# A change to a kernel

A Trainium2 kernel in raw Bass. Each change is traced through the code before it is run; then its result is given, and at the end why.

## The inputs

The reference program's inputs, by name, type and shape:

~~~text
x: float32 [4, 512, 256]
ctx_1024: float32 [4, 512, 256]
mask_Bx1xS2_ik0: int32 [4, 1, 512]
mask_BxSxS2_ik0: int32 [4, 512, 512]
L0_attn_Wq: float32 [256, 256]
L0_attn_bq: float32 [256]
L0_attn_Wk: float32 [256, 256]
L0_attn_bk: float32 [256]
L0_attn_Wv: float32 [256, 256]
L0_attn_bv: float32 [256]
L0_xattn_Wq: float32 [256, 256]
L0_xattn_bq: float32 [256]
L0_xattn_Wk: float32 [256, 256]
L0_xattn_bk: float32 [256]
L0_xattn_Wv: float32 [256, 256]
L0_xattn_bv: float32 [256]
L0_ffn_Wr: float32 [256, 8]
L0_ffn_br: float32 [8]
L0_ffn_W1: float32 [8, 256, 512]
L0_ffn_b1: float32 [8, 512]
L0_ffn_W2: float32 [8, 512, 256]
L0_ffn_b2: float32 [8, 256]
L1_attn_Wq: float32 [256, 256]
L1_attn_Wk: float32 [256, 256]
L1_attn_Wv: float32 [256, 256]
L1_attn_Wo: float32 [256, 256]
L1_xattn_Wq: float32 [256, 256]
L1_xattn_bq: float32 [256]
L1_xattn_Wk: float32 [256, 256]
L1_xattn_bk: float32 [256]
L1_xattn_Wv: float32 [256, 256]
L1_xattn_bv: float32 [256]
L1_xattn_Wo: float32 [256, 256]
L1_xattn_bo: float32 [256]
L1_ffn_Wqkv: float32 [6, 256, 3072]
L1_ffn_q_scale: float32 [6, 64]
L1_ffn_k_scale: float32 [6, 64]
L1_ffn_Wo: float32 [6, 1024, 256]
L1_ffn_ln_g: float32 [6, 256]
L1_ffn_ln_b: float32 [6, 256]
L1_ffn_W1: float32 [6, 256, 1364]
L1_ffn_b1: float32 [6, 1364]
L1_ffn_W2: float32 [6, 682, 256]
L1_ffn_b2: float32 [6, 256]
~~~

## The kernel

This version passes the check below. Parts that the changes do not touch are left out, as marked.

~~~python
from contextlib import ExitStack, contextmanager
import concourse.bass as bass
from concourse import mybir
P = 128
F32 = mybir.dt.float32
ALU = mybir.AluOpType
ACT = mybir.ActivationFunctionType
AX = mybir.AxisListType
PSUM_BANKS = 8
BANK = 512
LOWEST = -3.0e38
LN_EPS = 1e-5
MASKED = -1.0e30
class Psum:
    def __init__(self, shared, first=0, previous=None, single=False):
        self.first, self.previous, self.single = first, previous, single
        self.tensor, self.filled, self.drained = shared["psum"], shared["filled"], shared["drained"]
        self.earlier = shared["contents"]
        self.bank, self.number, self.per = {}, {}, [0] * PSUM_BANKS
    def fill(self, key, bank):
        assert key not in self.bank, key
        self.bank[key], self.number[key] = bank, self.per[bank] + 1
        self.per[bank] += 1
    def finish(self, shared, iterations):
        shared["contents"] = [n + iterations * m for n, m in zip(self.earlier, self.per)]
    def ap(self, key):
        return self.tensor[:, self.bank[key], :]
    def sem_filled(self, key):
        return self.filled[self.bank[key]]
    def sem_drained(self, key):
        return self.drained[self.bank[key]]
    def start(self, key, it):
        b = self.bank[key]
        return it * self.per[b] + (self.earlier[b] - self.first * self.per[b])
    def before(self, key, it):
        return self.start(key, it) + (self.number[key] - 1)
    def last_time(self, key, it):
        assert self.earlier[self.bank[key]] + self.number[key] > self.per[self.bank[key]]
        return self.start(key, it) + (self.number[key] - self.per[self.bank[key]])
    def count(self, key, it):
        return self.start(key, it) + self.number[key]
    def in_last_body(self, key, it):
        if key not in self.previous.bank:
            return None
        b = self.previous.bank[key]
        if self.single:
            return self.previous.count(key, it - 1)
        assert b == self.bank[key]
        assert self.per[b] - self.number[key] == self.previous.per[b] - self.previous.number[key]
        return self.count(key, it - 1)
class MlpStageWeights:
    PARTS = (0, 4, 2, 1, 3, 5)
    def __init__(self, nc, ctx, shared, w, tabs):
        L, D, QKV = w["Wqkv"].shape
        INNER, HID, TB, DH = QKV // 3, w["W2"].shape[1], 4, 64
        KC, OC, HC = D // P, INNER // P, -(-HID // P)
        HREM = HID - (HC - 1) * P
        def sb(name, shape):
            return ctx.enter_context(nc.sbuf_tensor("f_" + name, shape, F32, side="right"))
        def sem(name):
            return shared["sems"].enter_context(nc.semaphore("f_" + name))
# ... lines 62 to 79 left out
    def load_first(self, sp):
        sp.dma_start(self.rope[:], self.tabs["rope"]).then_inc(self.consts, 16)
        band, W = self.tabs["band"], P // 2
        sp.dma_start(self.band[0:W, :, 0:W], band[0:W, :, P:P + W]).then_inc(self.consts, 16)
        sp.dma_start(self.band[0:W, :, W:P], band[0:W, :, W:P]).then_inc(self.consts, 16)
        sp.dma_start(self.band[W:P], band[W:P, :, P:2 * P]).then_inc(self.consts, 16)
        self.load_scales(sp, 0)
        for i in self.PARTS:
            self.load_part(sp, 0, i)
        self.load_wo(sp, 0)
    def place_mlp(self, nc, ctx):
        _, KC, _ = self.wqkv.shape
        D = self.wo.shape[2]
        self.w1 = ctx.enter_context(nc.sbuf_tensor("f_w1", [P, KC, (2 * self.HC - 1) * P], F32))
        self.w2 = ctx.enter_context(nc.sbuf_tensor("f_w2", [P, self.HC, D], F32))
    def load_scales(self, sp, l):
        for i, name in enumerate(("q_scale", "q_swap", "k_scale", "k_swap")):
            sp.dma_start(self.qks[:, i, :], self.source[name][l].partition_broadcast(P)).then_inc(self.qks_landed, 16)
    def load_part(self, sp, l, i):
        cols = slice(i * self.HALF, (i + 1) * self.HALF)
        sp.dma_start(self.wqkv[:, :, cols], self.source["Wqkv"][l].rearrange("(c p) n -> p c n", p=P)[:, :, cols]
                     ).then_inc(self.qkv_landed[i], 16)
    def load_wo(self, sp, l):
        sp.dma_start(self.wo[:], self.source["Wo"][l].rearrange("(c p) n -> p c n", p=P)).then_inc(self.wo_landed, 16)
    def load_w1(self, sp, l):
        w = self.source
        source, full, W = w["W1"][l].rearrange("(c p) n -> p c n", p=P), (self.HC - 1) * P, P // 2
# ... lines 107 to 116 left out
    def load_w2(self, sp, l):
        w, full = self.source, (self.HC - 1) * P
        sp.dma_start(self.w2[:, 0:self.HC - 1, :],
                     w["W2"][l][0:full].rearrange("(c p) n -> p c n", p=P)).then_inc(self.w2_landed, 16)
        for row in (0, P // 2):
            sp.dma_start(self.w2[row:row + self.HREM, self.HC - 1, :], w["W2"][l][full:self.HID]
                         ).then_inc(self.w2_landed, 16)
            sp.dma_start(self.w2[row + self.HREM:row + self.HREM + 1, self.HC - 1, :],
                         w["b2"][l].partition_broadcast(1)).then_inc(self.w2_landed, 16)
def stage_l1_ffn(nc, shared, weights, before, out):
    ident, x_all = shared["ident"], shared["x"]
    w = weights.source
    L, D, QKV = w["Wqkv"].shape
    INNER = QKV // 3
    HID = w["W2"].shape[1]
    H, DH = 16, 64
    WINDOW = W = 64
    TB = 4
    NB = x_all.shape[1] // TB
    KC = D // P
    OC = INNER // P
    HC = -(-HID // P)
    HREM = HID - (HC - 1) * P
    HALF = INNER // 2
    G = H // 4
    QK_SCALE = 8.0
    PARTS = weights.PARTS
    with ExitStack() as ctx:
        def sb(name, shape):
            return ctx.enter_context(nc.sbuf_tensor("f_" + name, shape, F32))
        def sem(name):
            return shared["sems"].enter_context(nc.semaphore("f_" + name))
# ... lines 149 to 161 left out
        qT = sb("qT", [P, H // 2, P])
        kT = sb("kT", [P, H // 2, TB * P])
# ... lines 164 to 185 left out
        saved = sem("saved")
        tab_ready = sem("tab_ready")
        sq_ready = sem("sq_ready")
        rot_ready = sem("rot_ready")
        rope_done = sem("rope_done")
        ss_ready = sem("ss_ready")
        ssm_ready = sem("ssm_ready")
        rn_ready = sem("rn_ready")
        qk_ready = sem("qk_ready")
        nb_ready = sem("nb_ready")
        exp_ready = sem("exp_ready")
        rs_ready = sem("rs_ready")
        prob_ready = sem("prob_ready")
        part_weights, qks_weights, wo_weights = weights.qkv_landed, weights.qks_landed, weights.wo_landed
        w1_weights, w2_weights = weights.w1_landed, weights.w2_landed
        xs_ready = sem("xs_ready")
        stat_ready = sem("stat_ready")
        mv_ready = sem("mv_ready")
        eps_ready = sem("eps_ready")
# ... lines 205 to 217 left out
        N = G * TB
        NQ = 4 * TB
        ITS = L * NB
        ORDER = {0: 0, 2: 1, 1: 2, 3: 3}
        def heads(ap):
            return ap.rearrange("p (h d) -> p h d", d=DH)
        def body():
            def of(m):
                return -1 if m < 0 else 0
            for n in range(N):
                t, g = divmod(n, G)
                ahead, nxt = ((t + 2) % TB, int(t >= 2)), ((t + 1) % TB, int(t == TB - 1))
                def project(i):
                    return ("qkv", ahead[1], ahead[0], i)
                def rotate(i):
                    return ("rot", ahead[1], ahead[0], i)
                if n == N - 1:
                    yield ("f1b", -1)
                yield ("s", 0, n)
                yield ("pt", of(n - 2), n - 2)
                yield ("r", of(n - 1), n - 1)
                if g == 0:
                    yield from [("tr", 0, t, 1, n), project(0), ("tr", 0, t, 3, n), project(4)]
                elif g == 1:
                    yield from [("norm", nxt[1], nxt[0]), rotate(0), project(2)]
                    if n == 9:
                        yield ("xnt", -1, 0)
                    yield project(1)
                elif g == 2:
                    yield from [("tr", nxt[1], nxt[0], 0, n), rotate(2), rotate(1), project(3),
                                ("tr", nxt[1], nxt[0], 2, n)]
                else:
                    yield from [rotate(3), ("pow", ahead[1], ahead[0]), project(5)]
                yield from {
                    1: [("f2", -2, 0), ("f2", -2, 1)], 3: [("wo", -1, 3)],
                    4: [("tab", 1, 0)], 5: [("f2", -2, 2), ("f2", -2, 3)], 6: [("sum", -2)],
                    7: [("xt", 1, 0), ("wo", 0, 0), ("xt", 1, 1), ("ln", -1)], 8: [("end", -2), ("xn", -1)], 9: [("xnt", -1, 1)],
                    10: [("f1g", -1, 0), ("f1g", -1, 1)], 11: [("f1a", -1, 0), ("f1a", -1, 1), ("wo", 0, 1)],
                    12: [("tab", 1, 1), ("f1g", -1, 2), ("f1g", -1, 3)], 13: [("f1a", -1, 2), ("f1a", -1, 3)],
                    14: [("f1g", -1, 4), ("f1p", -1)],
                    15: [("f1a", -1, 4), ("wo", 0, 2)]}.get(n, ())
                yield ("e", 0, n)
                yield ("pv", of(n - 3), n - 3)
        full = list(body())
        banks, ring = {}, {"p": 0, "t": 0}
        for step in full:
            kind = step[0]
            if kind in ("xt", "xnt", "tr", "pt"):
                banks[step] = 2 + ring["t"] % 2
                ring["t"] += 1
            elif kind == "s":
                for i in range(2):
                    banks[step + (i,)] = 4 + i
            elif kind == "pv" and step[2] % 2 == 0:
                banks[("o",) + step[1:]] = 7
            elif kind in ("qkv", "wo", "f2", "f1g", "f1a", "f1p"):
                banks[step] = (0, 1, 6)[ring["p"] % 3]
                ring["p"] += 1
        def present(step, it):
            j = it + step[1]
            return 0 <= j < ITS and (step[0] not in ("sum", "end") or j >= ITS - NB)
        phases, ps = [], None
        for first, end in ((it, it + 1) for it in range(-1, ITS + 2)):
            ps = Psum(shared, first, ps, True)
            steps = [step for step in full if present(step, first)]
            for key, bank in banks.items():
# ... lines 284 to 287 left out
        def wait_filled(eng, ps, key, it):
            eng.wait_ge(ps.sem_filled(key), ps.count(key, it))
        def wait_drained(eng, ps, key, it):
            eng.wait_ge(ps.sem_drained(key), ps.count(key, it))
        def wait_drained_in_last_body(eng, ps, key, it):
            n = ps.in_last_body(key, it)
            if n is not None:
                eng.wait_ge(shared["drained"][ps.previous.bank[key]], n)
        def out_key(m):
            return ("o", -1 if m < 0 else 0, m - m % 2)
        def tile(it, t):
            return it % NB * TB + t
        def key_blocks(ap, t, half):
            blocks = ap.rearrange("p (k j) -> p k j", j=W)
            if half:
                return blocks[:, 2 * t:2 * t + 2, :]
            if t:
                return blocks[:, 2 * t - 1:2 * t + 1, :][:, ::-1, :]
            return blocks[:, 0:2 * TB:2 * TB - 1, :]
# ... lines 307 to 309 left out
        def _(sp):
            def announce(landed, each_load, l):
                sp.wait_ge(landed, (l * NB + 1) * each_load)
                sp.sem_inc(landed, (NB - 1) * each_load)
            def copy_near(ps, it, off, t):
                wait_drained(sp, ps, ("qkv", off, t, 5), it)
                sp.dma_start(v_near[0:W, t, :], v[0:W, t, :]).then_inc(near_ready[t], 16)
                if t + 1 < TB:
                    sp.dma_start(v_near[W:P, t + 1, :], v[W:P, t, :]).then_inc(near_ready[t + 1], 16)
            def shift(ps, it, b):
                at = (b - 1) % NB * TB
                wait_drained(sp, ps, ("wo", -1, TB - 1), it)
                sp.dma_start(xs[1:P, :, :], x_all[0:P - 1, at:at + TB, P:D]).then_inc(xs_ready, 16)
                sp.dma_start(xs[0:1, 1:TB, :], x_all[P - 1:P, at:at + TB - 1, P:D]).then_inc(xs_ready, 16)
            def load_old(n):
                if n:
                    sp.wait_ge(old_added, n)
                sp.dma_start(entering[:], before[:, n * TB:(n + 1) * TB, :]).then_inc(old_landed, 16)
            def one_body(ps, it, b, l, loads):
                def has(step):
                    return step[0] in [s[0] for s in full] and any(s == step for s in steps)
# ... lines 331 to 385 left out
        def _(pe):
            def transposes(key, it, parts):
                pe.wait_ge(ps.sem_drained(key), ps.before(key, it))
                for n, (slot, src) in enumerate(parts):
                    mm = nc.tensor.transpose(ps.ap(key)[:, slot * P:(slot + 1) * P], src, ident[:])
                mm.then_inc(ps.sem_filled(key), 1)
            pe.wait_ge(pads, 1)
            for steps, ps, it, _ in phases:
                for step in steps:
# ... lines 395 to 410 left out
                                                  start=c == 0, stop=c == KC - 1)
                        mm.then_inc(ps.sem_filled(step), 1)
                    elif kind == "tr":
                        t, i = step[2:4]
                        if i < 2:
                            pe.wait_ge(rope_done, (it + off) * NQ + 4 * t + ORDER[i] + 1)
                        else:
                            pe.wait_ge(qk_ready, (it + off) * 2 * TB + 2 * t + i - 1)
                        transposes(step, it, [(n, raw[:, (4 * t + i) % 8, n * P:(n + 1) * P]) for n in range(4)])
                    elif kind == "s":
                        t, g = divmod(step[2], G)
                        if g == 0:
                            for i in (0, 2):
                                if t:
                                    wait_drained(pe, ps, ("tr", 0, t, i, step[2] - 2), it)
                                else:
                                    wait_drained_in_last_body(pe, ps, ("tr", 1, t, i, N - 2), it)
                        if g == 2:
                            for i in (1, 3):
                                wait_drained(pe, ps, ("tr", 0, t, i, step[2] - 2), it)
                        for i in range(2):
                            key = step + (i,)
                            pe.wait_ge(ps.sem_drained(key), ps.before(key, it))
                        for n in range(2):
                            for half in range(2):
                                for i in range(2):
                                    key = step + (i,)
                                    rows = slice(i * DH, (i + 1) * DH)
                                    asks = slice(half * W, (half + 1) * W)
                                    mm = nc.tensor.matmul(ps.ap(key)[asks, n * P:(n + 1) * P],
                                                          qT[rows, 2 * g + n, asks],
                                                          key_blocks(kT[rows, 2 * g + n, :], t, half),
                                                          start=True, stop=True)
                                    if n == half == 1:
                                        mm.then_inc(ps.sem_filled(key), 1)
                    elif kind == "pt":
                        m = step[2]
                        pe.wait_ge(prob_ready, it * N + m + 1)
                        transposes(step, it, [(n, prob[:, (4 * m + n) % 16, :]) for n in range(4)])
                    elif kind == "pv":
                        m = step[2]
                        t, g = divmod(m % N, G)
                        if m % 2 == 0:
                            pe.wait_ge(ps.sem_drained(out_key(m)), ps.before(out_key(m), it))
                        if g == 0:
                            pe.wait_ge(near_ready[t], (it + off + 1) * (32 if t else 16))
                        if m >= -2:
                            wait_drained(pe, ps, ("pt", off, m), it)
                            out = ps.ap(out_key(m))
                        else:
                            wait_drained_in_last_body(pe, ps, ("pt", 0, m + N), it)
                            out = ps.previous.ap(out_key(m + N))
                        for i in range(2):
                            pair = 2 * g + i
                            for half in range(2):
                                for n in range(2):
                                    h = 2 * pair + n
                                    at = (2 * i + n) * P + half * W
                                    mm = nc.tensor.matmul(
                                        out[n * DH:(n + 1) * DH,
                                            pair % 4 * P + half * W:pair % 4 * P + (half + 1) * W],
                                        (v if half else v_near)[:, t, h * DH:(h + 1) * DH],
                                        pT[:, m % 2, at:at + W],
                                        start=True, stop=True, skip_group_check=True)
                        if m % 2 == 1:
                            mm.then_inc(shared["filled"][7], 1)
# ... lines 477 to 531 left out
        def evacuate_probs(eng, copy, ps, step, it):
            wait_filled(eng, ps, step, it)
            copy(pT[:, step[2] % 2, :], ps.ap(step)).then_inc(ps.sem_drained(step), 1)
        @block.scalar
        def _(act):
            act.wait_ge(pads, 1)
            for steps, ps, it, _ in phases:
                for step in steps:
# ... lines 540 to 553 left out
                    elif kind == "tr":
# ... lines 555 to 557 left out
                        n = 4 * (i % 2)
                        dst = qT[:, n:n + 4, :] if i < 2 else kT[:, n:n + 4, t * P:(t + 1) * P]
                        nc.scalar.copy(dst, src).then_inc(ps.sem_drained(step), 1)
                    elif kind == "e":
# ... lines 562 to 566 left out
                            ex = nc.scalar.activation(pr, pr, ACT.Exp, bias=nb[:, t % 2, h:h + 1],
                                                      scale=rq8[:, t, h:h + 1],
                                                      accum_out=sums[:, t % 2, h:h + 1])
                        ex.then_inc(exp_ready, 1)
                    elif kind == "pt" and step[2] % 2 == 0:
                        evacuate_probs(act, nc.scalar.copy, ps, step, it)
                    elif kind == "pv" and step[2] % 2 == 1:
                        m = step[2]
                        g = m % G
                        if m >= -2:
                            out, n = ps.ap(out_key(m)), ps.count(out_key(m), it)
                        else:
                            out, n = ps.previous.ap(out_key(m + N)), ps.in_last_body(out_key(m + N), it)
                        act.wait_ge(shared["filled"][7], n)
                        nc.scalar.copy(oT[:, 4 * (g // 2):4 * (g // 2) + 4, :],
                                       out.rearrange("p (n q) -> p n q", q=P)).then_inc(shared["drained"][7], 1)
                    elif kind == "xnt":
                        c = step[2]
                        if c == 0:
                            act.wait_ge(w1_weights, (it + off + 1) * 128)
                        wait_filled(act, ps, step, it)
                        nc.scalar.activation(xnT[:, c, :], ps.ap(step), ACT.Identity, bias=ln_b[:, c:c + 1],
# ... lines 589 to 599 left out
        def _(dve):
            def evac(out, in_):
                return nc.vector.tensor_copy(out, in_)
# ... lines 603 to 613 left out
            for steps, ps, it, _ in phases:
                for step in steps:
# ... lines 616 to 642 left out
                    elif kind == "norm":
# ... lines 644 to 646 left out
                        for i in range(2, 4):
                            dve.wait_ge(rope_done, (it + off) * NQ + 4 * t + ORDER[i] + 1)
                            k = heads(raw[:, (4 * t + i) % 8, :])
                            norm = rn[:, t % 2, 8 * i:8 * i + 8].unsqueeze(2).broadcast_to([P, 8, DH])
                            nc.vector.tensor_tensor(k, k, norm, ALU.mult).then_inc(qk_ready, 1)
                    elif kind == "s":
                        n = step[2]
                        t, g = divmod(n, G)
                        if n >= 2:
                            old = ("pt", -1 if n < 4 else 0, n - 4)
                            if old in ps.bank:
                                wait_filled(dve, ps, old, it)
                        else:
                            old = ("pt", 0, N + n - 4)
                            seen = ps.in_last_body(old, it)
                            if seen is not None:
                                dve.wait_ge(shared["filled"][ps.previous.bank[old]], seen)
                        for i in range(2):
                            key = step + (i,)
                            wait_filled(dve, ps, key, it)
                            for j in range(2):
                                h = 4 * g + 2 * j + i
                                red = nc.vector.tensor_tensor_reduce(
                                    prob[:, (4 * n + 2 * j + i) % 16, :],
                                    ps.ap(key)[:, j * P:(j + 1) * P],
                                    band[:, min(t, 1), :], 1.0, LOWEST, ALU.add, ALU.max,
                                    mx[:, t % 2, h:h + 1])
                            red.then_inc(ps.sem_drained(key), 1)
                        for i in range(2):
                            wait_drained(dve, ps, step + (i,), it)
                        nc.vector.scalar_tensor_tensor(
                            out=nb[:, t % 2, 4 * g:4 * g + 4], in0=mx[:, t % 2, 4 * g:4 * g + 4], scalar=-1.0,
                            in1=rq8[:, t, 4 * g:4 * g + 4], op0=ALU.mult, op1=ALU.mult).then_inc(nb_ready, 1)
                    elif kind == "pt" and step[2] % 2 == 1:
                        evacuate_probs(dve, evac, ps, step, it)
                    elif kind == "r":
                        m = step[2]
                        t, g = divmod(m % N, G)
                        dve.wait_ge(exp_ready, it * N + m + 1)
# ... lines 686 to 810 left out
def stage_wide(nc, shared, w_self, w_cross, rope, load_later):
    ident, x_all = shared["ident"], shared["x"]
    D = x_all.shape[2]
    TB = 4
    NB = x_all.shape[1] // TB
    S = TB * P
    KC = D // P
    BODIES = 2 * NB
    SCALE = (128.0 ** -0.5, float(D) ** -0.5)
    with ExitStack() as ctx:
        def sb(name, shape, dt=F32):
            return ctx.enter_context(nc.sbuf_tensor(f"w_{name}", shape, dt))
        def sem(name):
            return shared["sems"].enter_context(nc.semaphore(f"w_{name}"))
        xT = sb("xT", [P, KC, S])
        srcT = sb("srcT", [P, KC, S])
        qT = sb("qT", [P, 2, KC, S])
        kT = sb("kT", [P, 2, KC, S])
# ... lines 829 to 858 left out
        def body():
            early = {0: [("xt", 1, 0), ("xt", 1, 1)], 1: [("q", 1, 1)], 2: [("k", 1, 1)], 3: [("v", 1, 1)]}
            late = {0: [("q", 1, 0)], 1: [("k", 1, 0)], 2: [("v", 1, 0)], 3: []}
            for n in range(TB):
                off = -1 if n == 0 else 0
                yield from [("s", 0, n), ("max", 0, n), ("pt", off, n - 1), ("e", 0, n), *early[n],
                            ("pv", off, n - 1), *late[n]]
                if n == 1:
                    yield from [("ln", -1), ("bias", 1)]
                if n == 2:
                    yield ("norm", -1)
                if n == 3:
                    yield ("mask", 1)
        full = list(body())
        banks, ring = {}, 0
        for step in full:
# ... lines 875 to 884 left out
        def cross(j):
            return j >= NB
        def present(step, it):
            j = it + step[1]
            return 0 <= j < BODIES and (cross(j) or step[0] != "mask")
        phases, ps = [], None
        for it in range(-1, BODIES + 1):
# ... lines 892 to 898 left out
        def tile(j, t):
            return j % NB * TB + t
        def wait_filled(eng, ps, key, it):
            eng.wait_ge(ps.sem_filled(key), ps.count(key, it))
        def wait_drained(eng, ps, key, it):
            eng.wait_ge(ps.sem_drained(key), ps.count(key, it))
        def wait_filled_in_last_body(eng, ps, key, it):
            n = ps.in_last_body(key, it)
            if n is not None:
                eng.wait_ge(shared["filled"][banks[key]], n)
        def wait_drained_in_last_body(eng, ps, key, it):
            n = ps.in_last_body(key, it)
            if n is not None:
                eng.wait_ge(shared["drained"][banks[key]], n)
        def wait_filled_two_ago(eng, ps, kind, n, it):
            if n >= 1:
                key = (kind, -1 if n == 1 else 0, n - 2)
                if key in ps.bank:
                    wait_filled(eng, ps, key, it)
            else:
                wait_filled_in_last_body(eng, ps, (kind, 0, TB - 2), it)
        def wait_probs(eng, ps, it, n):
            if cross(it - (n < 0)):
                eng.wait_ge(exp_ready, (it - NB) * TB + n + 1)
            elif n < 0:
                wait_drained_in_last_body(eng, ps, ("s", 0, TB - 1), it)
            else:
                wait_drained(eng, ps, ("s", 0, n), it)
        block = ctx.enter_context(nc.Block())
        @block.sync
        def _(sp):
            def load_source(b):
                sp.dma_start(srcT[:], w_cross["ctxT"][b].rearrange("(c p) s -> p c s", p=P)).then_inc(src_ready, 16)
                sp.dma_start(mask_int[:], w_cross["mask"][b].partition_broadcast(P)).then_inc(mask_landed, 16)
            load_later(sp, load_source)
            for b in range(1, NB):
                _, ps, it = phases[NB + b - 1]
                wait_filled(sp, ps, ("v", 1, 1), it)
                sp.wait_ge(keep_ready, b)
                load_source(b)
        @block.tensor
        def _(pe):
            def empty(key, it):
                pe.wait_ge(ps.sem_drained(key), ps.before(key, it))
            for steps, ps, it in phases:
                for step in steps:
# ... lines 945 to 974 left out
                            mm = nc.tensor.matmul(ps.ap(step), w["W" + kind][:, c, e * P:(e + 1) * P],
                                                  (xT if kind == "q" else src)[:, c, :],
                                                  start=c == 0, stop=c == KC - 1)
# ... lines 978 to 1008 left out
                    elif kind == "pv":
                        n = step[2]
                        if n == 0:
                            for i in range(2):
                                wait_drained_in_last_body(pe, ps, ("v", 1, i), it)
                        wait_drained(pe, ps, ("pt", off, n), it)
                        empty(step, it)
                        for k in range(TB):
# ... lines 1017 to 1020 left out
        def _(act):
            for steps, ps, it in phases:
                for step in steps:
# ... lines 1024 to 1037 left out
                    elif kind == "e":
# ... lines 1039 to 1045 left out
                        else:
                            wait_filled_two_ago(act, ps, "pt", t, it)
                            nc.scalar.activation(prob[:, t % 2, :], ps.ap(("s", 0, t)), ACT.Exp, bias=bias,
                                                 scale=SCALE[0], accum_out=total
                                                 ).then_inc(ps.sem_drained(("s", 0, t)), 1)
                    elif kind == "pt":
                        n = step[2]
                        if n >= 0:
                            wait_filled_two_ago(act, ps, "pv", n, it)
                        else:
                            wait_filled_in_last_body(act, ps, ("pv", 0, TB - 3), it)
                        wait_filled(act, ps, step, it)
                        nc.scalar.copy(pT[:, n % 2, :], ps.ap(step)).then_inc(ps.sem_drained(step), 1)
        @block.vector
        def _(dve):
# ... lines 1061 to 1075 left out
            for steps, ps, it in phases:
                for step in steps:
# ... lines 1078 to 1106 left out
                    elif kind == "max":
# ... lines 1108 to 1110 left out
                        if cross(j):
                            wait_filled_two_ago(dve, ps, "pt", t, it)
                            wait_filled(dve, ps, key, it)
                            nc.vector.scalar_tensor_tensor(out=prob[:, t % 2, :], in0=ps.ap(key), scalar=SCALE[1],
# ... lines 1115 to 1117 left out
                            nc.vector.tensor_tensor_reduce(prob[:, t % 2, :], prob[:, t % 2, :], add_mask[:, t, :], 1.0,
                                                           LOWEST, ALU.add, ALU.max,
                                                           mx[:, at:at + 1]).then_inc(mx_ready, 1)
                        else:
                            wait_filled(dve, ps, key, it)
                            nc.vector.reduce_max(mx[:, at:at + 1], ps.ap(key), AX.X).then_inc(mx_ready, 1)
                        dve.wait_ge(mx_ready, j * TB + t + 1)
                        nc.vector.tensor_scalar(nb[:, at:at + 1], mx[:, at:at + 1], -1.0 if cross(j) else -SCALE[0],
                                                None, ALU.mult).then_inc(nb_ready, 1)
                    elif kind == "pv":
# ... lines 1128 to 1130 left out
                        wait_probs(dve, ps, it, n)
                        nc.vector.reciprocal(rs[:, at:at + 1], sums[:, at:at + 1]).then_inc(rs_ready, 1)
                        if t == 0:
                            dve.wait_ge(biased, j + 1)
# ... lines 1135 to 1139 left out
                    elif kind == "ln":
                        for t in range(TB):
                            if t == TB - 1:
                                wait_drained(dve, ps, ("pv", -1, -1), it)
                            else:
                                wait_drained_in_last_body(dve, ps, ("pv", 0, t), it)
                            ins = nc.vector.bn_stats(stat[:, t, :], x_all[:, tile(j, t), :])
                        ins.then_inc(stat_ready, 1)
# ... lines 1148 to 1179 left out
def stage_moe(nc, shared, w, rows, expert_rows):
    ident, x_all = shared["ident"], shared["x"]
    T, D = x_all.shape[1:]
    TB = 4
    NB = T // TB
    S = TB * P
    KC = D // P
    E = w["Wr"].shape[2]
    HID = w["W1"].shape[3]
    HC = HID // P
    TOP_K = 2
    J = T * TOP_K + E - 1
    JW = J + 1
    RING, YRING = 8, 4
    WHOLE = 12582912.0
    I32 = mybir.dt.int32
    with ExitStack() as ctx:
        def sb(name, shape, dt=F32):
            return ctx.enter_context(nc.sbuf_tensor(f"m_{name}", shape, dt))
        def sem(name):
            return shared["sems"].enter_context(nc.semaphore(f"m_{name}"))
# ... lines 1201 to 1210 left out
        earlier = sb("earlier", [P, P])
# ... lines 1212 to 1264 left out
        ps = Psum(shared, 0, None, True)
# ... lines 1266 to 1276 left out
        def wait_filled(eng, key):
            eng.wait_ge(ps.sem_filled(key), ps.count(key, 0))
        def wait_drained(eng, key):
            eng.wait_ge(ps.sem_drained(key), ps.count(key, 0))
        def wait_empty(eng, key):
            eng.wait_ge(ps.sem_drained(key), ps.before(key, 0))
        def wait_y_saved(eng, j):
            for i in range(YRING):
                eng.wait_ge(y_saved[i], 16 * len(range(i, j, YRING)))
        block = ctx.enter_context(nc.Block())
        @block.sync
        def _(sp):
            sp.dma_start(rows.rearrange("(t p) d -> p t d", p=P), x_all[:]).then_inc(rows_saved, 16)
            for j in range(J):
                sp.wait_ge(y_ready, j + 1)
                sp.dma_start(expert_rows[j * P:(j + 1) * P, :], y[:, j % YRING, :]).then_inc(y_saved[j % YRING], 16)
        @block.tensor
        def _(pe):
            def route(b):
                for c in range(KC):
                    wait_drained(pe, ("xt", b, c))
                if b == 0:
                    wait_empty(pe, "route")
                for t in range(TB):
                    at = (b * TB + t) * E
                    for c in range(KC):
                        mm = nc.tensor.matmul(ps.ap("route")[:, at:at + E], xT[:, b % 2, c, t * P:(t + 1) * P],
                                              w["Wr"][:, c, :], start=c == 0, stop=c == KC - 1)
                if b == NB - 1:
                    mm.then_inc(ps.sem_filled("route"), 1)
            def turn(j):
                key = ("tr", j)
                pe.wait_ge(landed[j % RING], (j // RING + 1) * 16)
                wait_empty(pe, key)
                for c in range(KC):
                    mm = nc.tensor.transpose(ps.ap(key)[:, c * P:(c + 1) * P], got[:, j % RING, c * P:(c + 1) * P], ident[:])
                mm.then_inc(ps.sem_filled(key), 1)
# ... lines 1314 to 1332 left out
            mm.then_inc(ps.sem_filled("before"), 1)
# ... lines 1334 to 1398 left out
        def _(dve):
            done = [0]
            def chained(ins):
                done[0] += 1
                ins.then_inc(routed, 1)
                dve.wait_ge(routed, done[0])
            def copy_W1(j):
                e = nc.vector.value_load(expert_int[0:1, j:j + 1], min_val=0, max_val=E - 1)
                nc.vector.tensor_copy(W1[:, j % 2], w["W1"][:, bass.ds(e, 1)].rearrange("p e c m -> p (e c) m")
                                      ).then_inc(W1_ready, 1)
# ... lines 1409 to 1438 left out
            chained(nc.vector.tensor_scalar(tiles_up[:], ps.ap("before")[:, T * E:(T + 1) * E], 1.0 / P,
                                            (P / 2 - 0.5) / P, ALU.mult, ALU.add))
            chained(nc.vector.tensor_scalar(tiles_up[:], tiles_up[:], WHOLE, None, ALU.add))
            chained(nc.vector.tensor_scalar(tiles[:], tiles_up[:], -WHOLE, None, ALU.add))
            chained(nc.vector.tensor_tensor(ahead[:], w["before"][:], tiles[:].unsqueeze(1).broadcast_to([P, E, E]),
                                            ALU.mult))
# ... lines 1445 to 1448 left out
                op0=ALU.mult, op1=ALU.add).then_inc(ps.sem_drained("before"), 1)
# ... lines 1450 to 1500 left out
            for b in range(NB):
                for t in range(TB):
                    x = x_all[:, b * TB + t, :]
                    for k in range(TOP_K):
                        at = J + n
                        dve.wait_ge(landed[at % RING], (at // RING + 1) * 16)
                        if k:
                            dve.wait_ge(summed, n)
# ... lines 1509 to 1528 left out
        def _(pool):
# ... lines 1530 to 1542 left out
            for b in range(NB):
                for t in range(TB):
                    for k in range(TOP_K):
# ... lines 1546 to 1549 left out
                        nc.gpsimd.indirect_dma_start(
                            got[:, at % RING, :], None, expert_rows,
                            bass.IndirectOffsetOnAxis(ap=slot_int[:, col:col + 1], axis=0)
                        ).then_inc(landed[at % RING], 16)
                        n += 1
                if b:
# ... lines 1556 to 1561 left out
def stage_heads(nc, shared, w_self, w_cross, preload):
    ident, x_all = shared["ident"], shared["x"]
    D = x_all.shape[2]
    TB = 4
    NB = x_all.shape[1] // TB
    S = TB * P
    KC = D // P
    H, DH, ROWS = 16, 16, 32
    HPC = P // ROWS
    QC = H // HPC
    N = TB * QC
    BODIES = 2 * NB
    scale = float(DH) ** -0.5
    with ExitStack() as ctx:
        def sb(name, shape, dt=F32):
            return ctx.enter_context(nc.sbuf_tensor(f"h_{name}", shape, dt))
        def sem(name):
            return shared["sems"].enter_context(nc.semaphore(f"h_{name}"))
        xT = sb("xT", [P, KC, S])
        srcT = sb("srcT", [P, KC, S])
        qT = sb("qT", [P, 2, QC, S])
        kT = sb("kT", [P, 2, QC, S])
# ... lines 1584 to 1613 left out
        def body():
            def of(m):
                return -1 if m < 0 else 0
            units = {1: ("q", 0), 2: ("k", 0), 5: ("q", 1), 6: ("k", 1), 9: ("q", 2), 10: ("k", 2), 13: ("q", 3),
                     14: ("k", 3)}
            for n in range(N):
                e, m = n - 1, n - 2
                first, second = [], []
                if n in units:
                    first.append((units[n][0], 1, units[n][1]))
                if n % 4 == 3:
                    t = (n - 7) // 4
                    first += [("den", of(t), t % TB), ("div", of(t), t % TB)]
                if n % 4 == 0:
                    t = (n - 8) // 4
                    first.append(("wo", of(t), t % TB))
                if n == 0:
                    first += [("xt", 1, 0), ("xt", 1, 1)]
                if n in (4, 12):
                    second.append(("v", 1, n // 8))
                yield ("s", 0, n)
                if n % 4 == 1:
                    t = (n - 5) // 4
                    yield ("rs", of(t), t % TB)
                yield from [("max", 0, n, 0), ("max", 0, n, 1), ("pt", of(m), m, 0), ("e", of(e), e, 0),
                            ("e", of(e), e, 1), ("pt", of(m), m, 1), *first, ("max", 0, n, 2), ("max", 0, n, 3),
                            ("pt", of(m), m, 2), ("e", of(e), e, 2), ("e", of(e), e, 3), ("pt", of(m), m, 3), *second]
                if n == 5:
                    yield ("ln", -1)
                if n == 6:
                    yield from [("norm", -1), ("bo", 1)]
                if n % 4 == 1:
                    yield ("mask", 0, TB - 1) if n == 1 else ("mask", 1, n // 4 - 1)
                yield ("pv", of(n - 3), n - 3)
        full = list(body())
        banks, ring = {}, 0
        for step in full:
# ... lines 1651 to 1661 left out
        def cross(j):
            return j >= NB
        def present(step, it):
            j = it + step[1]
            return 0 <= j < BODIES and (cross(j) or step[0] not in ("mask", "bo"))
        phases, ps = [], None
        for it in range(-1, BODIES + 1):
# ... lines 1669 to 1675 left out
        def keys(j, t):
            return S if cross(j) else (t + 1) * P
        def tile(j, t):
            return j % NB * TB + t
        def group(it, m):
            return it * N + m
        def wait_filled(eng, ps, key, it):
            eng.wait_ge(ps.sem_filled(key), ps.count(key, it))
        def wait_drained(eng, ps, key, it):
            eng.wait_ge(ps.sem_drained(key), ps.count(key, it))
        def wait_drained_in_last_body(eng, ps, key, it):
            n = ps.in_last_body(key, it)
            if n is not None:
                eng.wait_ge(shared["drained"][banks[key]], n)
        def out_key(m):
            return ("o", -1 if m < 0 else 0, m // QC % TB)
        block = ctx.enter_context(nc.Block())
# ... lines 1693 to 1695 left out
            def load_source(b):
                sp.dma_start(srcT[:], w_cross["ctxT"][b].rearrange("(c p) s -> p c s", p=P)).then_inc(src_ready, 16)
            def load_mask(n):
                b, t = divmod(n, TB)
                sp.dma_start(mask_int[:, n % 2, :], w_cross["mask"][b][t * P:(t + 1) * P, :]
                             ).then_inc(mask_landed[n % 2], 16)
# ... lines 1702 to 1715 left out
        def _(pe):
            def empty(key, it):
                pe.wait_ge(ps.sem_drained(key), ps.before(key, it))
            pe.wait_ge(pads, 1)
            pe.wait_ge(w_self["landed"], w_self["loads"])
            for steps, ps, it in phases:
                if it == NB - 1:
                    pe.wait_ge(w_cross["landed"], w_cross["loads"])
                for step in steps:
# ... lines 1725 to 1745 left out
                            mm = nc.tensor.matmul(ps.ap(step), w["W" + kind][:, c, e * P:(e + 1) * P],
                                                  (xT if kind == "q" else src)[:, c, :],
                                                  start=c == 0, stop=c == KC - 1)
# ... lines 1749 to 1782 left out
                    elif kind == "pv":
# ... lines 1784 to 1791 left out
                        for i in (2, 3):
                            if m >= -2:
                                wait_drained(pe, ps, ("pt", off, m, i), it)
                            else:
                                wait_drained_in_last_body(pe, ps, ("pt", 0, m + N, i), it)
                        out = ps.tensor[:, 1, :]
                        blocks = keys(j, t) // P
# ... lines 1799 to 1826 left out
        def copy_probs(eng, copy, ps, step, it):
            m, i = step[2:]
            width = keys(it + step[1], m // QC % TB)
            wait_filled(eng, ps, step, it)
            copy(pT[:, group(it, m) % 2 * HPC + i, 0:width], ps.ap(step)[:, 0:width]).then_inc(ps.sem_drained(step), 1)
# ... lines 1832 to 1878 left out
        def _(dve):
            nc.vector.memset(v[:, :, :, D:D + DH], 0.0).then_inc(pads, 1)
            dve.wait_ge(w_self["landed"], w_self["loads"])
            for steps, ps, it in phases:
# ... lines 1883 to 2001 left out
def mk_decoder(nc, ins, out):
    B, S, D = ins["x"].shape
    TILES = B * S // P
    rows = nc.dram_tensor("token_rows", [TILES * P, D], F32, kind="Internal").ap()
    expert_rows = nc.dram_tensor("expert_rows", [(2 * TILES + 7) * P, D], F32, kind="Internal").ap()
    scratch = nc.dram_tensor("x_before_mlp", [P, TILES, D], F32, kind="Internal").ap()
    with ExitStack() as ctx:
        def sb(c, name, shape, dt=F32):
            return c.enter_context(nc.sbuf_tensor(name, shape, dt))
        psum = ctx.enter_context(nc.psum_tensor("psum", [P, PSUM_BANKS, BANK], F32))
# ... lines 2012 to 2015 left out
        landed = {n: ctx.enter_context(nc.semaphore("landed_" + n)) for n in ("x", "x_rest", "a0", "x0", "moe", "a1", "x1")}
        shared["sems"] = ctx
        for n in ("filled", "drained"):
            shared[n] = [ctx.enter_context(nc.semaphore(f"bank{b}_{n}")) for b in range(PSUM_BANKS)]
        shared["contents"] = [8] * PSUM_BANKS
        made = ctx.enter_context(nc.semaphore("made"))
        with ExitStack() as attention:
            loads = []
            place = attention
            def weight(stage, name, shape, src):
                t = sb(place, f"w_{stage}_{name}", shape)
                loads.append((stage, t[:], src))
                return t
            def chunks(ap):
                return ap.rearrange("(c p) n -> p c n", p=P)
            ORDER = ("a0", "x0", "moe", "a1", "x1")
            a0, x0, moe, a1, x1 = {}, {}, {}, {}, {}
            KC = D // P
# ... lines 2034 to 2062 left out
            E, _, HID = ins["L0_ffn_W1"].shape
# ... lines 2064 to 2077 left out
            def load_later(sp, load_source):
                for st in ORDER:
                    for of, dst, src in loads:
                        if of == st:
                            sp.dma_start(dst, src).then_inc(landed[st], 16)
                    if st == "a0":
                        sp.dma_start(x_all[:, S // P:, :], x_tiles[:, S // P:, :]).then_inc(landed["x_rest"], 16)
                    elif st == "x0":
                        load_source(0)
            with nc.Block() as block:
                @block.sync
                def _(sp):
                    sp.dma_start(ident[:], ins["ident"]).then_inc(landed["x"], 16)
                    sp.dma_start(x_all[:, 0:S // P, :], x_tiles[:, 0:S // P, :]).then_inc(landed["x"], 16)
                @block.vector
                def _(dve):
                    for bank in range(PSUM_BANKS):
                        dve.sem_inc(shared["filled"][bank], 8)
                        dve.sem_inc(shared["drained"][bank], 8)
                    nc.vector.memset(half_pow[:], -0.5).then_inc(made, 1)
                    dve.wait_ge(made, 1)
# ... lines 2099 to 2106 left out
def tables():
    import numpy as np
    f32 = np.float32
    S, D, E, DH = 512, 256, 8, 64
# ... lines 2111 to 2121 left out
    half = np.arange(0, DH, 2, dtype=f32)
# ... lines 2123 to 2137 left out
def lay_out(inputs):
    import numpy as np
    a = {n: np.asarray(v) for n, v in inputs.items()}
    D = a["x"].shape[-1]
    g = {n: a[n] for n in ("x", "mask_Bx1xS2_ik0", "mask_BxSxS2_ik0")}
    g["ctxT"] = a["ctx_1024"].transpose(0, 2, 1)
    def columns(v, chunks):
        out = np.zeros(v.shape[:-1] + (chunks * P,), v.dtype)
        out[..., :v.shape[-1]] = v
        return out.reshape(v.shape[:-1] + (chunks, P)).swapaxes(-1, -2)
    def spaced(v):
        out = np.zeros(v.shape[:-1] + (D // 16, 32), v.dtype)
        out[..., :16] = v.reshape(v.shape[:-1] + (D // 16, 16))
        return out.reshape(v.shape[:-1] + (2 * D,))
# ... lines 2152 to 2181 left out
def kernel(**inputs):
# ... lines 2183 to 2189 left out
    ins = {n: nc.dram_tensor(f"in_{n}", v.shape, _mybir.dt.from_np(v.dtype), kind="ExternalInput").ap()
           for n, v in laid.items()}
    out = nc.dram_tensor("out", laid["x"].shape, F32, kind="ExternalOutput").ap()
# ... lines 2193 to 2196 left out
~~~

## The check

Each version is built for the chip and then run in the instruction-level simulator with its race detector on. The run must end, and the outputs must be finite and agree with the reference within bounds. A version can fail by a data race, a semaphore race, a deadlock, NaN or inf, wrong values, a read of memory that it has not written, or a refusal by the build. The simulator fills memory that was never written with NaN and refuses most reads of bytes that still belong to an earlier tile.

## Change 1, to the kernel above

~~~diff
--- before.py
+++ after.py
@@ -257,7 +257,8 @@
                     14: [("f1g", -1, 4), ("f1p", -1)],
                     15: [("f1a", -1, 4), ("wo", 0, 2)]}.get(n, ())
                 yield ("e", 0, n)
-                yield ("pv", of(n - 3), n - 3)
+                if n % 2:
+                    yield from [("pv", of(n - 3), n - 3), ("pv", of(n - 2), n - 2)]
         full = list(body())
         banks, ring = {}, {"p": 0, "t": 0}
         for step in full:
@@ -417,7 +418,7 @@
                         else:
                             pe.wait_ge(qk_ready, (it + off) * 2 * TB + 2 * t + i - 1)
                         transposes(step, it, [(n, raw[:, (4 * t + i) % 8, n * P:(n + 1) * P]) for n in range(4)])
-                    elif kind == "s":
+                    elif kind == "s" and step[2] % 2 == 0:
                         t, g = divmod(step[2], G)
                         if g == 0:
                             for i in (0, 2):
@@ -431,18 +432,20 @@
                         for i in range(2):
                             key = step + (i,)
                             pe.wait_ge(ps.sem_drained(key), ps.before(key, it))
-                        for n in range(2):
-                            for half in range(2):
-                                for i in range(2):
-                                    key = step + (i,)
-                                    rows = slice(i * DH, (i + 1) * DH)
-                                    asks = slice(half * W, (half + 1) * W)
-                                    mm = nc.tensor.matmul(ps.ap(key)[asks, n * P:(n + 1) * P],
-                                                          qT[rows, 2 * g + n, asks],
-                                                          key_blocks(kT[rows, 2 * g + n, :], t, half),
-                                                          start=True, stop=True)
-                                    if n == half == 1:
-                                        mm.then_inc(ps.sem_filled(key), 1)
+                        for m in (0, 1):
+                            for n in range(2):
+                                for half in range(2):
+                                    for i in range(2):
+                                        key = ("s", 0, step[2] + m, i)
+                                        rows = slice(i * DH, (i + 1) * DH)
+                                        asks = slice(half * W, (half + 1) * W)
+                                        at = (2 * m + n) * P
+                                        mm = nc.tensor.matmul(ps.ap(key)[asks, at:at + P],
+                                                              qT[rows, 2 * (g + m) + n, asks],
+                                                              key_blocks(kT[rows, 2 * (g + m) + n, :], t, half),
+                                                              start=True, stop=True)
+                                        if n == half == 1:
+                                            mm.then_inc(ps.sem_filled(key), 1)
                     elif kind == "pt":
                         m = step[2]
                         pe.wait_ge(prob_ready, it * N + m + 1)
@@ -454,12 +457,8 @@
                             pe.wait_ge(ps.sem_drained(out_key(m)), ps.before(out_key(m), it))
                         if g == 0:
                             pe.wait_ge(near_ready[t], (it + off + 1) * (32 if t else 16))
-                        if m >= -2:
-                            wait_drained(pe, ps, ("pt", off, m), it)
-                            out = ps.ap(out_key(m))
-                        else:
-                            wait_drained_in_last_body(pe, ps, ("pt", 0, m + N), it)
-                            out = ps.previous.ap(out_key(m + N))
+                        wait_drained(pe, ps, ("pt", off, m), it)
+                        out = ps.ap(out_key(m))
                         for i in range(2):
                             pair = 2 * g + i
                             for half in range(2):
@@ -573,10 +572,7 @@
                     elif kind == "pv" and step[2] % 2 == 1:
                         m = step[2]
                         g = m % G
-                        if m >= -2:
-                            out, n = ps.ap(out_key(m)), ps.count(out_key(m), it)
-                        else:
-                            out, n = ps.previous.ap(out_key(m + N)), ps.in_last_body(out_key(m + N), it)
+                        out, n = ps.ap(out_key(m)), ps.count(out_key(m), it)
                         act.wait_ge(shared["filled"][7], n)
                         nc.scalar.copy(oT[:, 4 * (g // 2):4 * (g // 2) + 4, :],
                                        out.rearrange("p (n q) -> p n q", q=P)).then_inc(shared["drained"][7], 1)
@@ -668,7 +664,7 @@
                                 h = 4 * g + 2 * j + i
                                 red = nc.vector.tensor_tensor_reduce(
                                     prob[:, (4 * n + 2 * j + i) % 16, :],
-                                    ps.ap(key)[:, j * P:(j + 1) * P],
+                                    ps.ap(key)[:, (n % 2 * 2 + j) * P:(n % 2 * 2 + j + 1) * P],
                                     band[:, min(t, 1), :], 1.0, LOWEST, ALU.add, ALU.max,
                                     mx[:, t % 2, h:h + 1])
                             red.then_inc(ps.sem_drained(key), 1)
~~~

### Trace

1. The hunks.
- `body()`: `pv` steps move to odd n only, as the pair (n-3, n-2). Touches step order, bank 7, `pT`, `oT`.
- PE `s`: runs only for even `step[2]`.
- PE score matmuls: one step now computes groups g and g+1 into banks 4 and 5, columns `(2*m+n)*P`, heads `2*(g+m)+n`; increments `filled[4]`, `filled[5]` twice.
- PE `pv`: the `m < -2` branch goes; keys `("pt", off, m)`, `out_key(m)`.
- ACT `pv`: the same branch goes.
- DVE `s`: reads columns `(n%2*2+j)*P` of banks 4 and 5.

2. Shapes. G=4, N=16, W=64. `at` runs 0, 128, 256, 384, so the last write ends at column 512 = `BANK`. Even steps have g=0 or 2, so `2*(g+m)+n` runs 0..3 or 4..7, inside `qT[P, 8, P]`. t is the same for n and n+1, since (0,1) and (2,3) never cross a tile. Each matmul has `start=True, stop=True` and overwrites its own columns; `first_mm` clears bits, not data, so neighbouring columns survive.

3. Are qT and kT ready for the added group? At g=0 PE waits `("tr", 0, t, i, step[2]-2)` drained for i=0,2, which wrote `qT[:, 0:4]` and `kT[:, 0:4, ...]`; groups 0 and 1 use heads 0..3. At g=2 it waits i=1,3, heads 4..7, for groups 2 and 3. Both waits cover the pair. The reads only move earlier, so the later overwrites of `qT` by the `tr` copies stand further behind them.

4. Counts on banks 4 and 5. `banks` still registers `step + (i,)` for every n, so `number` is n+1 and `per` is 16. Let S be `start(key, it)`. At n=0 PE waits `drained[4] >= S+0` and `drained[5] >= S+0`, and increments each `filled` to S+1 (m=0), then S+2 (m=1). At n=2 it waits `drained >= S+2`, which DVE's steps 0 and 1 supply; at n=14 it waits S+14 and fills to S+16. Totals match, and the reuse of a bank by the next pair is ordered after both DVE reads.

5. Is the inside of a pair ordered? PE at n=0 issues 8 matmuls for m=0; the last two carry `mm.then_inc(ps.sem_filled(key), 1)` under `n == half == 1`, for bank 4 (i=0) then bank 5 (i=1). It then issues 8 matmuls for m=1 with no wait between: the only `sem_drained` waits are in the loop over `step + (i,)` above. DVE at `("s", 0, 0)` does `wait_filled(dve, ps, key, it)` with `count` = S+1, met by the m=0 increment. It then reads `ps.ap(key)[:, 0:128]` and `[:, 128:256]` of bank 4 on all 128 partitions. PE's m=1 matmuls write bank 4, columns 256..511, partitions 0..63 and 64..127, so all four quadrants. DVE's read waits for nothing at S+2, and PE's m=1 writes wait for no `drained` at S+1.

6. Does another wait of DVE close it? Before the read DVE waits only for `("pt", ..., n-4)` filled, a transpose that PE issued two steps earlier, ahead of this `s` step. Earlier DVE steps in `full` wait on PE steps that also precede `("s", 0, n)` in the list. Nothing after the m=1 matmuls is awaited. The bytes are disjoint, but the Trainium skill's "PSUM — Partial Sum Buffer" states that a TensorE write and a VectorE read on the same bank and quadrant collide even at disjoint columns, and that guarding must be by bank. In the old code `drained >= before(key)` for odd n was that guard; the condition `step[2] % 2 == 0` removes it. So banks 4 and 5 carry an unordered PE write and DVE read, first at `("s", 0, 0)` of it=0, and at every even n up to 14.

7. Odd reads. DVE at n=1 waits `filled >= S+2`, the m=1 increment, and reads columns 256..511: j=0 gives `(2+0)*P`, matching `at=(2*1+0)*P`, head h=4g+2j+i against pair `2g+j`, rows i. Values are indexed correctly. The repeated increments of `filled[4]` sit on matmuls, which the skill's "TensorE: Matmul & The Clock Gate" says complete in program order, so S+1 always means m=0.

8. `pv` indices. n=1 yields m=-2,-1 with off -1; n=3 yields 0,1; n=15 yields 12,13. Old set: -3..12; new set: -2..13. With -2,-1 standing for 14,15 of the previous body, all sixteen are covered once. m is never below -2, so the removed branches, with `wait_drained_in_last_body(... ("pt", 0, m+N))`, are dead. `("pt", of(n-2), n-2)` gives keys -2..13, each present under the same off. `out_key(-2)` = `("o", -1, -2)` is registered by the even step; `out_key(-1)`: -1 % 2 = 1 gives -2, the same key. Bank 7 has eight fills per full body, as before.

9. `pT` slots. Even m stays at n=m+3; odd m moves from m+3 to m+2. Write after read: the copy of pt(m+2) into `pT[:, m%2]` waits its fill, a transpose at n=m+4, which PE issues after pv(m) at n≤m+3. Closed by PE order. Read after write: pv(m) for odd m waits `("pt", off, m)` drained; pt(m) is yielded earlier in the same n, and DVE's `evacuate_probs` needs only that fill. At n=3, pv(1) waits pt(1), which waited `prob_ready` from `("r", 0, 1)` at n=2. No cycle.

10. `oT`. ACT's copy for odd m moves one step earlier: m=1 (`oT[:, 0:4]`) at n=3, m=3 at n=5, m=5 at n=7 end. Is the earlier tile's `wo` finished with it? `("wo", -1, 3)` stands at n=3 before the `pv` yields; ACT waits `filled[7]` from pv(1), issued after it on PE. Likewise `("wo", 0, 0)` at n=7 precedes pv(5), `("wo", 0, 1)` at n=11 precedes pv(9), `("wo", 0, 2)` at n=15 precedes pv(13). The overwrite is ordered through that fill. The waits of `wo` itself, and SP's `one_body`, which may name `pv` steps, are left out. `near_ready[t]` is awaited at g=0, even m, whose place is unchanged.

11. Weighing. Counts, indices, `pT` and `oT` close; no new space or operand kind appears. The one fault is step 6: the missing order between the m=1 matmuls and DVE's even read in banks 4 and 5 holds on every schedule, from the first attention step. Whether the race detector counts disjoint columns of one bank as a conflict, the Trainium skill does not say, but the check lists a PSUM bank conflict as a race. The forecast is a data race on banks 4 and 5.

Verdict before the run: it fails with a data race (chance of passing: 22 in 100).

### Result

The version failed with a data race.

~~~text
PsumBankConflict: PSUM bank conflict (core 0): DVE READ(psum) and the earlier PE WRITE(psum) both use PSUM bank 4, partitions 0-31, and nothing orders them: the earlier instruction is PE instruction #5576 and engine DVE is only synchronized with PE instructions through #5570.
Prior Instruction I-19052 :  PE Matmult out=[dt.float32@psum_set+2432:[[4096, 64], [1, 128]]] in=[dt.float32@f_kT_set+1536:[[4096, 64], [448, 2], [1, 64]], dt.float32@f_qT_set+384:[[1024, 64], [1, 64]]] start_tensor_calc=True stop_tensor_calc=True tile_size=(64, 64) tile_position=(0, 0) 
Current Instruction I-42298 : DVE TENSOR_TENSOR_REDUCE_ADD_MAX wait:S[bank4_filled]>=173 out=[dt.float32@f_prob_set:[[2048, 128], [1, 128]], dt.float32@f_mx_set:[[32, 128], [1, 1]]] in=[dt.float32@psum_set+2048:[[4096, 128], [1, 128]], dt.float32@f_band_set:[[256, 128], [1, 128]], -300000000000000000000000000000000000000, 1] isa_opcode=174 verify=True op_name=TENSOR_TENSOR_REDUCE_ADD_MAX rd1_en=True subdim=0 shape=CustomDveShape.TTSS imm2=0.0 row=1 perf_max=0 stateful=False 
~~~

## Trying a fix

Steps 5 and 6 found it: PE #5576 is an m=1 matmul in bank 4, column 384; S[bank4_filled]>=173 covers only m=0's increment, #5570. DVE's even read must wait for the pair's second count, in banks 4 and 5 alike; waiting there keeps PE's pairing.

~~~diff
--- before.py
+++ after.py
@@ -660,5 +660,5 @@
                         for i in range(2):
                             key = step + (i,)
-                            wait_filled(dve, ps, key, it)
+                            wait_filled(dve, ps, ("s", 0, n | 1, i), it)
                             for j in range(2):
                                 h = 4 * g + 2 * j + i
~~~

For even n the key with n | 1 counts one more fill, the last m=1 matmul of that bank; for odd n nothing changes. PE's next pair still waits for both drains, so no write meets a read. PE issues the pair without a wait inside it, so the longer wait cannot deadlock. The counts of both semaphores stay. The remaining risk is a left-out wait, in wo or SP, upset by the moved pv steps. Chance of passing: 86 in 100.

The patched version passed the check.

The patched version passed, which confirms that waiting for the pair's last fill of each bank orders the even read after the m=1 writes; it was not run on a chip. The patch cures the fault and keeps the paired matmuls and moved `pv` steps. It gives up the even read beginning before group g+1 is written, an overlap that the shared bank forbids. Another place to mend would be PE: a wait there for the even step's drains before the m=1 matmuls would also order the two accesses. That was not run.

## Why change 1 failed

The rule comes from the Trainium skill's "PSUM — Partial Sum Buffer": two engines may not touch one bank and quadrant unordered, even at disjoint columns. In banks 4 and 5 the original kernel incremented `filled` on each score step's last matmul into the bank and waited on `sem_drained` before every fill.

A chip would be harmed whenever the accesses overlap: that page reports `PSUM_COLLISION` and wrong reads (not run).

The trace in hindsight. Steps 5 and 6 decided it, with the right cause, bank and columns; the message shows n=0, t=0. Step 5's "the only `sem_drained` waits are in the loop over `step + (i,)`" is false: the `wait_drained(pe, ps, ("tr", ...))` calls also wait on `sem_drained`, for banks 2 and 3, before any matmul, so the finding stands. Step 11's "the check lists a PSUM bank conflict as a race" is false: the check as printed names no bank conflict. The result settles step 11's doubt: the detector counts disjoint columns of one bank as a conflict. Step 6's "guarding must be by bank" is stricter than the page, whose rule is bank and quadrant together; here the m=1 matmuls write all four quadrants, so the finding stands. Step 3's wait at g=0 is the one for t above 0; at t=0 PE waits through `wait_drained_in_last_body` for the previous body's `("tr", 1, t, i, N - 2)`, which covers the same slots. The "heads" 0..7 of steps 1 and 3 are slots of `qT` and `kT`, each holding two of the 16 heads. Step 6's claim about earlier DVE steps, step 9's source of `prob_ready` and step 10's `wo` reads of `oT` rested on left-out lines; the patched version keeps the same `pv` order and passed.

To carry over. When two matmul groups share one PSUM bank and quadrant, check that each read by another engine is ordered against every matmul into them, not only against those that write the columns it reads: either the reader waits for the last of these matmuls, or the later matmuls wait for the read.
